# A change to a kernel

A Trainium2 kernel in raw Bass. Each change is traced through the code before it is run; then its result is given, and at the end why.

## The inputs

From the reference program:

~~~python
kernel_name = 'mk_decoder_preln_d1_seqx_r8_6490e1'
~~~

The reference program's inputs, by name, type and shape:

~~~text
x: float32 [16, 128, 256]
ctx_512: float32 [16, 128, 64]
L0_attn_Wr: float32 [256, 256]
L0_attn_br: float32 [256]
L0_attn_Wk: float32 [256, 256]
L0_attn_bk: float32 [256]
L0_attn_Wv: float32 [256, 256]
L0_attn_bv: float32 [256]
L0_attn_Wg: float32 [256, 256]
L0_attn_bg: float32 [256]
L0_attn_Wo: float32 [256, 256]
L0_attn_bo: float32 [256]
L0_attn_ln_g: float32 [256]
L0_attn_ln_b: float32 [256]
L0_attn_maa_k: float32 [256]
L0_attn_maa_v: float32 [256]
L0_attn_maa_r: float32 [256]
L0_attn_maa_g: float32 [256]
L0_attn_time_decay: float32 [32]
L0_attn_time_faaaa: float32 [32]
L0_xattn_Wq: float32 [256, 256]
L0_xattn_Wkv_expand: float32 [512, 64]
L0_xattn_Wout: float32 [256, 256]
L0_ffn_router_w: float32 [8, 256]
L0_ffn_w_gate: float32 [8, 256, 176]
L0_ffn_w_up: float32 [8, 256, 176]
L0_ffn_w_down: float32 [8, 176, 256]
L0_ffn_sw_gate: float32 [256, 704]
L0_ffn_sw_up: float32 [256, 704]
L0_ffn_sw_down: float32 [704, 256]
L0_ffn_shared_gate_w: float32 [256]
~~~

## The kernel

This version passes the check below. Parts that the changes do not touch are left out, as marked.

~~~python
from contextlib import ExitStack
import concourse.bass as bass
from concourse import mybir
F32 = mybir.dt.float32
F32R = mybir.dt.float32r
BF16 = mybir.dt.bfloat16
I32 = mybir.dt.int32
ALU = mybir.AluOpType
ACT = mybir.ActivationFunctionType
AX = mybir.AxisListType.X
P = 128
NEG = -1.0e30
def decoder_layer(nc, x, ctx_in, Wr, br, Wk, bk, Wv, bv, Wg, bg, Wo, bo, ln_g, ln_b,
                  maa_k, maa_v, maa_r, maa_g, time_decay, time_faaaa, Wq, Wkv, Wout,
                  router_w, w_gate, w_up, w_down, sw_gate, sw_up, sw_down, shared_gate_w, out):
    B, T, C = x.shape
    H = time_decay.shape[0]
    N = C // H
    L = ctx_in.shape[2]
    XH = 16
    XD = C // XH
    E, _, I = w_gate.shape
    SI = sw_gate.shape[1]
    KC = C // P
    GB = 4
    NG = B // GB
    GT = GB * T
    HT = GT // 2
    NR = E * I
    NF = NR + SI
    FB = -(-NF // P)
    FP = FB * P
    FN = 2 * FB
    TICKS = FN + 2
    LN_EPS = 1e-5
    GN_EPS = 1e-5 * 64
    assert T == P and KC == 2 and GT == 512 and N == 8 and XD == 16 and NF - (FB - 1) * P == 64
    es = ExitStack()
    with es:
        def sb(name, shape, dt):
            return es.enter_context(nc.sbuf_tensor(name, shape, dt))
        def sb_with_view(name, view, shape):
            at = -(-nc.sbuf_base // 32) * 32
            t = sb(name, shape, F32R)
            return t, nc.alloc_sbuf_tensor_at(view, shape, F32, offset=at)
        def sem(name):
            return es.enter_context(nc.semaphore(name))
        ident = sb("ident", [P, P], F32)
        identb = sb("identb", [P, P], BF16)
# ... lines 50 to 60 left out
        maskS = sb("maskS", [P, P], BF16)
# ... lines 62 to 67 left out
        BR, BK, BG, LNG, LNB, MR, MK, MV, MG = range(9)
# ... lines 69 to 78 left out
        CWS = 3
# ... lines 80 to 89 left out
        A = sb("A", [P, 10240], F32)
# ... lines 91 to 94 left out
        XX = A[:, 2048:3072].rearrange("p (k b t) -> p k b t", k=KC, b=GB)
        vt = tokx
        gact = A[:, 3072:4096].rearrange("p (k n) -> p k n", k=KC)
        VW = 4 * N
# ... lines 99 to 104 left out
        att = A[:, R2:R2 + 4096].rearrange("p (s n) -> p s n", s=8)
        kbd = A[:, R2:R2 + 2048].rearrange("p (m w t) -> p m w t", m=KC, w=2)
        xvp = A[:, R2 + 2048:R2 + 4096].rearrange("p (b h n) -> p b h n", b=GB, h=XH)
        QT = GT // 2
        ysb = rT
        def y_part_of(e):
            return A[:, e * QT:(e + 1) * QT]
        cT = A[:, 1024:1024 + HT]
        gn_var = A[:, 1024 + GT:1024 + GT + P]
        gn_y = A[:, 1024 + GT + P:1024 + GT + 2 * P]
        gn_t = A[:, 1024 + GT + 2 * P:1024 + GT + 3 * P]
        tok1 = A[:, 0:1024].rearrange("p (b c) -> p b c", b=GB)
        xT1 = A[:, 1024:2048].rearrange("p (k n) -> p k n", k=KC)
        qT = A[:, 5120:6144].rearrange("p (m t) -> p m t", m=KC)
        pex = A[:, 0:2048].rearrange("p (i n) -> p i n", i=4)
        yT = gact
        pex2 = pexB[:].rearrange("p z k n -> p (z k) n")
        bonus = pexB[:].rearrange("p z k n -> p (z k n)").rearrange("p (h t) -> p h t", h=H // 2)
        def score_base(g, b):
            return 4 * (b % 2) if g == 0 else 0
        def weights_of(g, b):
            return pex2 if g == 0 and b % 2 else pex
        def attend_bank(g, b):
            return score_base(g, b) if g == 0 else 4
        SWAP = list(range(XD, 2 * XD)) + list(range(XD))
        def attend_released(g, b):
            return (o_taken, (g - 1) * 4 + b) if g else (yT_ready, b)
        tok2 = A[:, 5120:6144].rearrange("p (b c) -> p b c", b=GB)
        S = sb("S", [P, 400], F32)
        taken = [0]
        def small(n, w):
            taken[0] += n * w
            return S[:, taken[0] - n * w:taken[0]].rearrange("p (n w) -> p n w", n=n)
        lg = small(GB, E + 2)
        r_m = small(4, GB)
        r_a, r_o1, r_o2, r_l2 = (small(GB, E) for _ in range(4))
        r_z, r_e, r_d, r_w = (small(GB, 2) for _ in range(4))
        cw = small(GB, E + 1)
        lgT = S[:, 64:64 + P]
        assert taken[0] <= 256 + 32
        y_sq = S[:, 0:QT]
        rec = S[:, 0:QT]
        spare = S[:, 288:289]
        td = S[:, 320:320 + H]
        tf = S[:, 352:352 + H]
        dist = A[:, R2 + 3656:R2 + 3656 + P]
# ... lines 151 to 153 left out
        cwD = nc.dram_tensor("cw_rows", (NG, E + 1, GT), F32, kind="Internal").ap()
        PSB = es.enter_context(nc.psum_tensor("bank", [P, 8, 512], F32))
        PS = [PSB[:, i, :] for i in range(8)]
# ... lines 157 to 225 left out
        q_ready = sem("q_ready")
        x_scored = sem("x_scored")
# ... lines 228 to 249 left out
        r_step = sem("r_step")
        r_exp = sem("r_exp")
        cw_ready = sem("cw_ready")
        cw_turned = sem("cw_turned")
        cwT_ready = sem("cwT_ready")
        cw_out = sem("cw_out")
        cwb_in = [sem(f"cwb_in{s}") for s in range(CWS)]
        last_cwb_in = [sem(f"last_cwb_in{s}") for s in range(8)]
        gu_ready = sem("gu_ready")
        silu_done = sem("silu_done")
        gu_used = sem("gu_used")
        h_scaled = sem("h_scaled")
        h_hi = sem("h_hi")
        h_lo = sem("h_lo")
        down_done = sem("down_done")
        x3_ready = sem("x3_ready")
        out_done = sem("out_done")
        R_EXP = 14
        R_STEPS = 20
        GN_STEPS = 13
        HEADVAR_MADE = 2 + 1 + 3
        CONSTS = HEADVAR_MADE + 1 + 3 * GB + 2 + 2 + E + 9 + 3
        block = es.enter_context(nc.Block())
        sq = [Wr, Wk, Wv, Wg, Wo, Wq, Wout]
        W_V, W_O, W_Q, W_OUT, W_KV, W_RT = 2, 4, 5, 6, 7, 8
        sq_raw = [rawS[:].rearrange("p j c -> p (j c)")[:, n * 512:(n + 1) * 512].rearrange("p (o i) -> p o i", o=KC) for n in range(7)]
        flatS = rawS[:].rearrange("p j c -> p (j c)")
        kv_raw = flatS[:, 3584:4096].rearrange("p (o d l) -> p o d l", o=4, d=2)
        rw_raw = flatS[0:E + 2, 4096:4096 + C]
        W_BANK = [0, 1, 5, 6, 7, 0, 1, 6, 7]
        W_SINCE = {W_Q: 0, W_OUT: 1, W_KV: 3, W_RT: W_O}
        W_EARLY = 4
        SCORE_BANKS = [0, 1, 2, 3, 5, 6, 7]
        def taken_by_act(n):
            return n + 1 if n < W_V else n
        wd = w_down.rearrange("e i h -> (e i) h")
        RB = NR // P
        SB = SI // P
        NU = (FB - 1) * P
        FW = [(wGh, wGl, rawG, 0, FP), (wGh, wGl, rawG, 1, FP), (wUh, wUl, rawU, 0, NU), (wUh, wUl, rawU, 1, NU)]
        FD = [(0, 6), (6, RB), (RB, RB + SB)]
        NFW = len(FW) + len(FD) + 1
        def split_part(n, pool_side):
            if n < 4:
                hi, lo, raw, k, width = FW[n]
                w = slice(FCUT, width) if pool_side else slice(0, FCUT)
                return hi[:, k, w], lo[:, k, w], raw[:, k, w]
            if n < 7:
                j0, j1 = FD[n - 4]
                cut = j0 + 2 * (j1 - j0) // 3
                w = slice(cut, j1) if pool_side else slice(j0, cut)
                return wDh[:, w, :], wDl[:, w, :], rawD[:, w, :]
            return wDh[0:64, FB - 1, :], wDl[0:64, FB - 1, :], rawD[0:64, FB - 1, :]
        FCUT = 2 * NF // 3
        def packed(n):
            return n % FB == FB - 1
        def hidden(n):
            return slice(0, P // 2) if packed(n) else slice(0, P)
        def up_part(bank, n):
            return bank[P // 2:P, 0:HT] if packed(n) else bank[:, HT:GT]
        def split_hi(n):
            if n < 4:
                hi, lo, raw, k, width = FW[n]
                return hi[:, k, 0:width], raw[:, k, 0:width]
            if n < 7:
                j0, j1 = FD[n - 4]
                return wDh[:, j0:j1, :], rawD[:, j0:j1, :]
            return wDh[0:64, FB - 1, :], rawD[0:64, FB - 1, :]
        def expert_rows(j):
            cuts = sorted({j * P, min((j + 1) * P, NF)} | {n * I for n in range(1, E + 1) if j * P < n * I < (j + 1) * P})
            return [(a - j * P, b - j * P, min(a // I, E)) for a, b in zip(cuts, cuts[1:])]
        def cw_bank(g):
            return 6 if g + 1 < NG else 1
        CW_DMAS = [len(expert_rows(n % FB)) for n in range(FN)]
        def cwb_landed(g, n):
            c = g * FN + n
            return 16 * sum(CW_DMAS[m % FN] for m in range(c % CWS, c + 1, CWS))
        LAST_C = (NG - 1) * FN
        AHEAD = 10
        SILU_AHEAD = 8
        LAST_BANKS = [5, 6, 2, 3, 4]
        LAST_HB, LAST_HT, LAST_CW = 12, 6, 8
        hb_last = A[:, R2:R2 + LAST_HB * HT].rearrange("p (s n) -> p s n", s=LAST_HB)
        cwb_last = A[:, LAST_HT * 2 * HT:LAST_HT * 2 * HT + LAST_CW * HT].rearrange("p (s n) -> p s n", s=LAST_CW)
        def last_cwb_landed(n):
            return 16 * sum(CW_DMAS[m] for m in range(n % LAST_CW, n + 1, LAST_CW))
        POINTS = ["n0", "n1", "n2", "n3", "n4", "n5"] + [f"x{b}{p}" for b in range(GB) for p in "abc"] + ["y0", "r0", "r1", "r2", "r3"]
        COUNT = dict(n0=1, n1=2, n2=2, n3=2, n4=1, n5=1, y0=2, r0=2, r1=1, r2=1, r3=1)
# ... lines 338 to 341 left out
        def ticks_at(g, point):
            first = sum(COUNT[p] for p in POINTS[:POINTS.index(point)])
            return range(first, first + COUNT[point])
        SPLIT_AT_END = dict(act=("y0",) + tuple(f"x{b}b" for b in range(GB)), pool=("n2", "y0") + tuple(f"x{b}b" for b in range(GB)))
        def split_late(engine, g, n):
            return 1 <= n <= FN and not any(n - 1 == ticks_at(g, p)[-1] for p in SPLIT_AT_END[engine])
        HIGH_AT = dict(n1=(3, 4), n2=(5, 6, 7))
        LOW_AT = dict(n5=(1, 2, 3), x0a=(0, 4, 5), r2=(6, 7))
        LOW_POOL_AT = dict(n5=(3,), x1c=(4,), x3c=(5, 6))
        @block.sync
        def _(sp):
# ... lines 353 to 362 left out
            sp.dma_start(rw_raw[0:E, :], router_w).then_inc(w_in[W_RT], 16)
            sp.dma_start(rw_raw[E:E + 1, :], shared_gate_w.unsqueeze(0)).then_inc(w_in[W_RT], 16)
            for n, v in ((LNG, ln_g), (LNB, ln_b)):
                with nc.allow_non_contiguous_dma(reason="256 values"):
# ... lines 367 to 383 left out
            def ffn_tick(f, n):
# ... lines 385 to 391 left out
                for half, when in ((0, FB + 8), (1, TICKS - 1)):
                    if n == when:
                        sp.wait_ge(x3_ready, f * 2 + half + 1)
                        bs = slice(f * GB + 2 * half, f * GB + 2 * half + 2)
                        sp.dma_start(out[bs].rearrange("b t c -> t b c"), res[:, f % 2, 2 * half:2 * half + 2, :]).then_inc(out_done, 16)
            def point(g, name):
                if g:
                    for n in ticks_at(g, name):
                        ffn_tick(g - 1, n)
# ... lines 401 to 421 left out
            for n in range(FN):
                if n >= LAST_CW:
                    sp.wait_ge(h_scaled, LAST_C + n - LAST_CW + 1)
                for a, b, e in expert_rows(n % FB):
                    hs = slice((n // FB) * HT, (n // FB + 1) * HT)
                    sp.dma_start(cwb_last[a:b, n % LAST_CW, :], cwD[NG - 1, e, hs].partition_broadcast(b - a)).then_inc(last_cwb_in[n % LAST_CW], 16)
                if n == FN - 1:
                    for half in range(2):
                        sp.wait_ge(x3_ready, (NG - 1) * 2 + half + 1)
                        bs = slice((NG - 1) * GB + 2 * half, (NG - 1) * GB + 2 * half + 2)
                        sp.dma_start(out[bs].rearrange("b t c -> t b c"), res[:, (NG - 1) % 2, 2 * half:2 * half + 2, :]).then_inc(out_done, 16)
            sp.wait_ge(out_done, 32 * NG)
        @block.gpsimd
        def _(pool):
            done = [0]
            def made(ins):
                done[0] += 1
                ins.then_inc(consts, 1)
                pool.wait_ge(consts, done[0])
            made(pool.memset(ident[:], 0.0))
            made(pool.affine_select(out=ident[:], in_=ident[:], compare_op=ALU.not_equal, fill=1.0, base=0,
                                    pattern=[[-1, P]], channel_multiplier=1))
            pool.sem_inc(ident_made, 1)
            pool.iota(dist, pattern=[[1, P]], base=-1, channel_multiplier=-1,
                      allow_small_or_imprecise_dtypes=True).then_inc(dist_made, 1)
            pool.wait_ge(dist_made, 1)
            pool.tensor_scalar(dist, dist, 0.0, None, ALU.max).then_inc(dist_made, 1)
            made(pool.memset(mhalf[:], -0.5))
            made(pool.memset(headvar[:], 1.0 / N))
            for base, sign in ((0, 1), (N - 1, -1)):
                made(pool.affine_select(out=headvar[:], in_=headvar[:], compare_op=ALU.is_ge, fill=0.0, base=base,
                                        pattern=[[sign * P, KC], [-sign * N, H]], channel_multiplier=sign))
            assert done[0] == HEADVAR_MADE, done[0]
            made(pool.memset(vpad, 0.0))
            VPAD_MADE = done[0]
            made(pool.memset(identb[:], 0.0))
            made(pool.affine_select(out=identb[:], in_=identb[:], compare_op=ALU.not_equal, fill=1.0, base=0,
                                    pattern=[[-1, P]], channel_multiplier=1))
            made(pool.memset(maskS[:], 0.0))
            made(pool.affine_select(out=maskS[:], in_=maskS[:], compare_op=ALU.is_ge, fill=NEG, base=0,
                                    pattern=[[-1, P]], channel_multiplier=1))
            made(pool.memset(onesp[:], 0.0))
            for w in range(2):
                made(pool.memset(onesp[:, w, XD * w:XD * w + XD], 1.0))
            for n in range(E):
                made(pool.memset(rev[:, n:n + 1], float(E - n)))
            def layer_rstd(s, g):
                i = 0 if s == 0 else 1
                pool.wait_ge(ln_var[s], g + 1)
                pool.tensor_tensor(rstd[:, i, :], ve[:, i, :], mhalf[:], ALU.pow).then_inc(ln_rstd[s], 1)
            layer_rstd(0, 0)
            def zero_edge(g):
                if g:
                    pool.wait_ge(t_ready, g * 16)
                pool.memset(xnT[:, :, :, 0:1], 0.0).then_inc(edge_zero, 1)
            zero_edge(0)
            def receptance(g, u):
                m, b = u // 4, u % 4
                if b == 0:
                    pool.wait_ge(r_ready, g * 2 + m + 1)
                if u == 0:
                    pool.wait_ge(mask_cols, 1)
                    if g:
                        pool.wait_ge(xn_turned[2], g * 4)
                if u >= 2:
                    pool.wait_ge(s_ready, g * 32 + 4 * (u - 1))
                pool.tensor_tensor(rbd[:, u % 2, :, :], rT[:, m, b * T:(b + 1) * T].unsqueeze(1).to_broadcast([P, 4, T]),
                                   mcol[:].unsqueeze(2).to_broadcast([P, 4, T]), ALU.mult).then_inc(rbd_ready, 1)
            for b in range(GB):
                rows = headsel[32 * b:32 * b + 32]
                made(pool.memset(rows, 1.0))
                for base, sign in ((0, 1), (N - 1, -1)):
                    made(pool.affine_select(out=rows, in_=rows, compare_op=ALU.is_ge, fill=0.0, base=base,
                                            pattern=[[sign * P, KC], [sign, P]], channel_multiplier=-sign * N))
            made(pool.memset(selc[:], 0.0))
            for base in range(0, -P, -XH):
                made(pool.affine_select(out=selc[:], in_=selc[:], compare_op=ALU.not_equal, fill=1.0, base=base,
                                        pattern=[[-1, XH]], channel_multiplier=1))
            assert done[0] == CONSTS, done[0]
            def decay_cut_half(n):
                hs = slice(n * H // 2, (n + 1) * H // 2)
                pool.wait_ge(decay_exp, n + 1)
                pool.affine_select(out=decay[:, hs, :], in_=decay[:, hs, :], compare_op=ALU.is_gt, fill=0.0, base=0,
                                   pattern=[[0, H // 2], [1, P]], channel_multiplier=-1).then_inc(decay_cut, 1)
            def diagonal(n):
                hs = slice(H // 2 + n * H // 4, H // 2 + (n + 1) * H // 4)
                pool.wait_ge(decay_cut, 2)
                pool.wait_ge(bonus_made, n + 1)
                pool.tensor_tensor(decay[:, hs, :], decay[:, hs, :], bonus[:, n * H // 4:(n + 1) * H // 4, :], ALU.add).then_inc(decay_high, 1)
# ... lines 511 to 514 left out
            def low_part(f, n):
                c = f * FN + n
                pool.wait_ge(h_hi, c + 1)
                hr = hidden(n)
                pool.tensor_tensor(hT[hr, c % 2, 1, :], hb[hr, c % 2, :], hT[hr, c % 2, 0, :].bitcast(F32),
                                   ALU.subtract).then_inc(h_lo, 1)
            def ffn_tick(f, n):
                if split_late("pool", f + 1, n):
                    low_part(f, n - 1)
                if n < FN:
                    c = f * FN + n
                    pool.wait_ge(gu_used, c + 1)
                    pool.wait_ge(cwb_in[c % CWS], cwb_landed(f, n))
                    hr = hidden(n)
                    pool.tensor_tensor(hb[hr, c % 2, :], hb[hr, c % 2, :], cwb[hr, c % CWS, :], ALU.mult).then_inc(h_scaled, 1)
            def split_low(n):
                pool.wait_ge(f_hi, n + 1)
                hi, lo, raw = split_part(n, True)
                pool.tensor_tensor(lo, raw, hi.bitcast(F32), ALU.subtract).then_inc(f_lo[1], 1)
            def point(g, name):
                if g:
                    for n in ticks_at(g, name):
                        ffn_tick(g - 1, n)
                    if name in SPLIT_AT_END["pool"]:
                        low_part(g - 1, n)
                else:
                    for n in LOW_POOL_AT.get(name, ()):
                        if name == "n5":
                            pool.wait_ge(xn_ready[1], GB)
                        split_low(n)
            for g in range(NG):
# ... lines 546 to 555 left out
                pool.wait_ge(xres_in, g * 16 + 16)
                pool.tensor_tensor(res[:, g % 2], res[:, g % 2], boB[:].unsqueeze(1).to_broadcast([P, GB, C]), ALU.add).then_inc(xbo_ready, 1)
                point(g, "n0")
                pool.wait_ge(y_part, g * 8 + 8)
# ... lines 560 to 570 left out
                for b in range(GB):
                    point(g, f"x{b}a")
                    point(g, f"x{b}b")
                    for i in range(4):
                        pool.wait_ge(p_exp, g * 16 + 4 * b + i + 1)
                        e3 = weights_of(g, b)[:, i, :].rearrange("p (h t) -> p h t", h=4)
                        pool.affine_select(out=e3, in_=e3, compare_op=ALU.is_ge, fill=0.0, base=0,
                                           pattern=[[0, 4], [1, T]], channel_multiplier=-1).then_inc(p_ready, 1)
                    if b == 0 and g + 1 < NG:
                        layer_rstd(0, g + 1)
# ... lines 581 to 590 left out
            def scale_last(n):
                hr = hidden(n)
                h = hb_last[hr, n % LAST_HB, :]
                pool.wait_ge(gu_used, LAST_C + n + 1)
                pool.wait_ge(last_cwb_in[n % LAST_CW], last_cwb_landed(n))
                pool.tensor_tensor(h, h, cwb_last[hr, n % LAST_CW, :], ALU.mult).then_inc(h_scaled, 1)
# ... lines 597 to 606 left out
        def _(act):
# ... lines 608 to 611 left out
            def take_weight(n, dst):
                act.wait_ge(w_tp, n + 1)
                act.activation(dst, PS[W_BANK[n]][:, :].rearrange("p (i o) -> p i o", i=KC), ACT.Copy).then_inc(w_taken, 1)
# ... lines 615 to 617 left out
            def mixed_input(g):
                act.wait_ge(xn_turned[0], g * 4 + 4)
                act.wait_ge(edge_zero, g + 1)
                act.activation(xnT[:, 0, :, 1:T + 1], PS[2][:, :].rearrange("p (b t) -> p b t", b=GB), ACT.Copy).then_inc(xnT_act, 1)
            def take_rk(g, key):
                if g == 0 and not key:
                    act.wait_ge(row_in, 16 * 8)
                for m in range(2) if not key else ():
                    act.wait_ge(proj_done, g * 8 + m + 1)
                    act.activation(rT[:, m, :], PS[4 if m == 0 else 2][:, :], ACT.Identity, bias=cols[:, BR, m:m + 1]).then_inc(r_ready, 1)
                for m in range(2) if key else ():
                    act.wait_ge(proj_done, g * 8 + 2 + m + 1)
                    act.activation(kT[:, m, :], PS[3 + m][:, :], ACT.Identity, bias=cols[:, BK, m:m + 1]).then_inc(k_ready, 1)
            def take_g(g):
                for m in range(2):
                    act.wait_ge(proj_done, g * 8 + 6 + m + 1)
                    act.activation(gact[:, m, :], PS[4 if m == 0 else 2][:, :], ACT.Silu, bias=cols[:, BG, m:m + 1]).then_inc(g_ready, 1)
            def pad_v(g, u):
                half, b = u // 4, u % 4
                if u == 0:
                    act.wait_ge(v_ready, g * 2 + 2)
                    if g == 0:
                        act.wait_ge(consts, HEADVAR_MADE + 1)
                if u >= 2:
                    act.wait_ge(y_part, g * 8 + u - 1)
                act.activation(vpad[:, u % 2, :].rearrange("p (h n) -> p h n", n=VW)[:, :, 0:N],
                               vt[:, b, half * P:(half + 1) * P].rearrange("p (h n) -> p h n", n=N), ACT.Copy).then_inc(vpad_ready, 1)
            def take_y(g, e):
                act.wait_ge(y_part, g * 8 + 2 * (e + 1))
                if e:
                    act.wait_ge(var_done, g * 4 + e)
                act.activation(y_part_of(e), PS[4][:, 0:QT], ACT.Copy).then_inc(y_copied, 1)
                act.activation(y_sq, PS[4][:, 0:QT], ACT.Square).then_inc(y_squared, 1)
            def high_part(f, n):
                c = f * FN + n
                act.wait_ge(h_scaled, c + 1)
                if c >= 2:
                    act.wait_ge(down_done, c - 1)
                act.activation(hT[hidden(n), c % 2, 0, :], hb[hidden(n), c % 2, :], ACT.Copy).then_inc(h_hi, 1)
            def ffn_tick(f, n):
                if split_late("act", f + 1, n):
                    high_part(f, n - 1)
                if n < FN:
                    c = f * FN + n
                    act.wait_ge(gu_ready, c + 1)
                    if c >= 2:
                        act.wait_ge(h_lo, c - 1)
                    act.activation(hb[hidden(n), c % 2, :], PS[5 + c % 2][hidden(n), 0:HT], ACT.Silu).then_inc(silu_done, 1)
            def silu_last(n):
                act.wait_ge(gu_ready, LAST_C + n + 1)
                if n >= LAST_HB:
                    act.wait_ge(h_lo, LAST_C + n - LAST_HB + 1)
                act.activation(hb_last[hidden(n), n % LAST_HB, :], PS[LAST_BANKS[n % 5]][hidden(n), 0:HT], ACT.Silu).then_inc(silu_done, 1)
            def split_high(n):
                act.wait_ge(f_in[n], 48 if n < 2 else 32 if n < 4 else 16)
                if n == 4:
                    act.wait_ge(w_tp, 9)
                hi, raw = split_hi(n)
                act.activation(hi, raw, ACT.Copy).then_inc(f_hi, 1)
            def point(g, name):
                if g:
                    for n in ticks_at(g, name):
                        ffn_tick(g - 1, n)
                    if name in SPLIT_AT_END["act"]:
                        if name[0] == "x":
                            act.activation(spare, mhalf[:, 0:1], ACT.Exp).then_inc(exp_table, 1)
                        high_part(g - 1, n)
                else:
                    for n in HIGH_AT.get(name, ()):
                        split_high(n)
            def decay_powers(n):
                if n == 0:
                    act.wait_ge(td_neg, 1)
                    act.wait_ge(dist_made, 2)
                for h in range(n * H // 2, (n + 1) * H // 2):
                    last = act.activation(decay[:, h, :], dist, ACT.Exp, scale=td[:, h:h + 1])
                last.then_inc(decay_exp, 1)
            def bonus_half(n):
                if n == 0:
                    act.wait_ge(row_in, 16 * 8)
                for h in range(n * H // 4, (n + 1) * H // 4):
                    last = act.activation(bonus[:, h, :], ident[:], ACT.Copy, scale=tf[:, H // 2 + h:H // 2 + h + 1])
                last.then_inc(bonus_made, 1)
# ... lines 701 to 713 left out
            for g in range(NG):
# ... lines 715 to 744 left out
                for m in range(2):
                    act.wait_ge(qp_ready, g * 2 + m + 1)
                    act.activation(qT[:, m, :], PS[3 + m][:, :], ACT.Copy, scale=float(XD) ** -0.5).then_inc(q_ready, 1)
                if g == 0:
                    act.activation(spare, mhalf[:, 0:1], ACT.Exp).then_inc(exp_table, 1)
                def take_maxima(b):
                    act.wait_ge(nm_turned, g * 4 + b + 1)
                    act.activation(nmT[:], PS[score_base(g, b)].bitcast(BF16)[:, 0:P], ACT.Copy).then_inc(nmT_ready, 1)
                def exponentials(b, banks):
                    for i in banks:
                        act.wait_ge(t_ready, g * 16 + 4 * b + i + 1)
                        if i == 0 and b and g:
                            act.wait_ge(o_part, g * 4 + b)
                        elif i == 0 and b >= 2:
                            act.wait_ge(o_part, g * 4 + b - 1)
                        act.activation(weights_of(g, b)[:, i, :], PS[score_base(g, b) + i][:, :], ACT.Exp).then_inc(p_exp, 1)
                def first_heads(b):
                    act.wait_ge(o_part, g * 4 + b + 1)
                    if b:
                        act.wait_ge(yT_ready, g * 4 + b)
                    src = PS[4][:, 0:2 * P]
                    act.activation(rec, src, ACT.Copy, scale=xcol[:, 1:2]).then_inc(o_copied, 1)
                    act.activation(yT[:, :, b * T:(b + 1) * T], src.rearrange("p (m t) -> p m t", m=KC), ACT.Copy, scale=xcol[:, 0:1]).then_inc(o_copied, 1)
# ... lines 768 to 821 left out
        def _(pe):
            mm = nc.tensor.matmul
            def turn_weight(n):
# ... lines 825 to 840 left out
                last.then_inc(w_tp, 1)
            def turn_norm(s, g, src, bank):
                for b in range(GB):
                    pe.wait_ge(xn_ready[s], g * 4 + b + 1)
                    for k in range(KC):
                        last = nc.tensor.transpose(PS[bank + k][:, b * T:(b + 1) * T], src[:, b, k * P:(k + 1) * P], ident[:])
                    last.then_inc(xn_turned[s], 1)
            def idle_product(n, bank, early=False):
                for _ in range(n):
                    if early:
                        mm(PS[bank][:, 0:P], ident[:], ident[:], start=True, stop=True)
                    else:
                        mm(PS[bank][:, :], identb[:], identb[:].unsqueeze(1).to_broadcast([P, 4, P]), start=True, stop=True)
            RING = [4, 2, 3]
            def project(g, i):
                for m in range(2):
# ... lines 857 to 876 left out
                    last.then_inc(proj_done, 1)
            def three(out_ap, wh, wl, xh, xl, start, stop, skip=False):
                mm(out_ap, wh, xh, start=start, stop=False, skip_group_check=skip)
                mm(out_ap, wh, xl, start=False, stop=False, skip_group_check=skip)
                return mm(out_ap, wl, xh, start=False, stop=stop, skip_group_check=skip)
# ... lines 882 to 918 left out
            def ffn_tick(f, n):
                if n < FN:
                    gate_up(f, n)
                if 2 <= n < FN + 2:
                    down(f, n - 2)
            def point(g, name):
                if g:
                    for n in ticks_at(g, name):
                        ffn_tick(g - 1, n)
# ... lines 928 to 943 left out
            for g in range(NG):
                def scores(u):
# ... lines 946 to 954 left out
                    for i in range(4):
# ... lines 956 to 964 left out
                        rows = slice(32 * i, 32 * i + 32)
                        mm(PS[SCORE_BANKS[n % 7]][:, :], kT[rows, m, t], rbd[rows, u % 2, :, :], start=True, stop=True).then_inc(s_ready, 1)
                def mixed(u):
                    b, e = u % 4, u // 2
                    if u % 2 == 0 and e:
                        pe.wait_ge(y_squared, g * 4 + e)
                    pe.wait_ge(vpad_ready, g * 8 + u + 1)
                    pe.wait_ge(pt_ready, g * 32 + 4 * u + 4)
                    for j in range(4):
                        for i in range(4):
                            a = (4 * i + j) * VW - j * N
                            last = mm(PS[4][32 * i:32 * i + 32, (b % 2) * T:(b % 2 + 1) * T], vpad[:, u % 2, a:a + VW],
                                      att[:, (u % 2) * 4 + i, j * T:(j + 1) * T], start=j == 0, stop=j == 3, skip_group_check=True)
                    last.then_inc(y_part, 1)
                def variance(e):
                    m, pair = e // 2, e % 2
                    pe.wait_ge(y_squared, g * 4 + e + 1)
                    for q in range(2):
                        b = 2 * pair + q
                        last = mm(PS[4][32 * b:32 * b + 32, (2 + m) * P:(3 + m) * P], headvar[:, m, :], y_sq[:, q * T:(q + 1) * T],
                                  start=True, stop=True, skip_group_check=True)
                    last.then_inc(var_done, 1)
# ... lines 987 to 1002 left out
                for m in range(2):
                    for e in range(2):
                        rows = slice(L * e, L * e + L)
                        mm(PS[1 + e][:, m * HT:(m + 1) * HT], wK[rows, m * P:(m + 1) * P], cT[rows, :], start=m == 0, stop=True,
                           skip_group_check=True).then_inc(kp_ready, 1)
                for q in range(2):
                    for e in range(2):
# ... lines 1010 to 1015 left out
                if g == 0:
                    pe.wait_ge(consts, CONSTS)
                    idle_product(10, 7)
                if g:
# ... lines 1020 to 1033 left out
                def out_projection(src, ready, w, banks, done):
                    for q in range(2):
                        for k in range(KC):
# ... lines 1037 to 1042 left out
                            for b in range(2):
                                t = slice((2 * q + b) * T, (2 * q + b + 1) * T)
                                last = mm(PS[banks[q]][:, b * C:(b + 1) * C], src[:, k, t], w[:, k, :], start=k == 0 and b == 0,
                                          stop=k == 1, skip_group_check=True)
                        last.then_inc(done, 1)
                out_projection(gact, [(y_gated, g * 2 + 1), (y_gated, g * 2 + 2)], wO, (4, 0), wo_ready)
# ... lines 1049 to 1052 left out
                turn_norm(1, g, tok1, 1)
                point(g, "n5")
                pe.wait_ge(xT1_act, g + 1)
                pe.wait_ge(xT1_dve, g + 1)
                for m in range(2):
                    if m == 1:
                        pe.wait_ge(x1_ready, g * 2 + 1)
                    for k in range(KC):
                        last = mm(PS[3 + m][:, :], wX[:, 0, k, m * P:(m + 1) * P], xT1[:, k, :], start=k == 0, stop=k == 1)
                    last.then_inc(qp_ready, 1)
                def query_scores(b):
                    t = slice(b * T, (b + 1) * T)
                    for i in range(4):
                        if g == 0 and b >= 2:
                            pe.wait_ge(p_exp, g * 16 + 4 * (b - 2) + i + 1)
                            if i == 0:
                                pe.wait_ge(*attend_released(g, b - 1))
                        elif g == 0 and b == 1 and i == 0:
                            pe.wait_ge(q_ready, g * 2 + 2)
                        elif g and b:
                            pe.wait_ge(p_exp, g * 16 + 4 * (b - 1) + i + 1)
                        mm(PS[score_base(g, b) + i][:, :], identb[:], maskS[:].unsqueeze(1).to_broadcast([P, 4, P]), start=True, stop=False,
                           skip_group_check=True)
                        if b == 0 and i == 2:
                            pe.wait_ge(q_ready, g * 2 + 2)
                    for m in range(2):
                        for i in range(4):
                            rows = slice(32 * i, 32 * i + 32)
                            mm(PS[score_base(g, b) + i][:, m * 2 * P:(m + 1) * 2 * P], qT[rows, m, t], kbd[rows, m, :, t], start=False, stop=True,
                               skip_group_check=True).then_inc(x_scored, 1)
                def turn_maxima(b):
                    pe.wait_ge(nm_ready, g * 4 + b + 1)
                    nc.tensor.transpose(PS[score_base(g, b)].bitcast(BF16)[:, 0:P], nm2[:].rearrange("p r z h -> p (r z h)"),
                                        identb[:]).then_inc(nm_turned, 1)
                def key_scores(b):
                    t = slice(b * T, (b + 1) * T)
                    pe.wait_ge(nmT_ready, g * 4 + b + 1)
                    for h in range(4):
                        for i in range(4):
                            rows = slice(32 * i, 32 * i + 32)
                            mm(PS[score_base(g, b) + i][:, h * T:(h + 1) * T], selc[rows, 4 * i + h:4 * i + h + 1].to_broadcast([32, P]), nmT[rows, :],
                               start=h == 0, stop=False, skip_group_check=True)
                    for h in range(4):
                        for i in range(4):
                            rows = slice(32 * i, 32 * i + 32)
                            last = mm(PS[score_base(g, b) + i][:, h * T:(h + 1) * T], kbd[rows, h // 2, h % 2, t], qT[rows, h // 2, t], start=False, stop=True,
                                      skip_group_check=True)
                            if h == 3:
                                last.then_inc(t_ready, 1)
                def attend(b):
                    pe.wait_ge(p_ready, g * 16 + 4 * b + 4)
                    if b and g:
                        pe.wait_ge(*attend_released(g, b))
                    if g:
                        for m in range(2):
                            for w in range(2):
                                for i in range(4):
                                    a = (2 * w + m) * T
                                    last = mm(PS[4][32 * i:32 * i + 32, a:a + T], xvp[:, b, 8 * m + 2 * i + w, :],
                                              pex[:, i, (2 * m + w) * T:(2 * m + w + 1) * T], start=True, stop=True, skip_group_check=True)
                        last.then_inc(o_part, 1)
                        return
                    for m in range(2):
                        for s in range(2):
                            for w in range(2):
                                for i in range(4):
                                    v = xvp[:, b, 8 * m + 2 * i + w, :] if s == 0 else onesp[:, w, :]
                                    a = (2 * s + m) * T
                                    last = mm(PS[attend_bank(g, b)][32 * i:32 * i + 32, a:a + T], v, weights_of(g, b)[:, i, (2 * m + w) * T:(2 * m + w + 1) * T],
                                              start=w == 0, stop=w == 1, skip_group_check=True)
                    last.then_inc(o_part, 1)
# ... lines 1124 to 1200 left out
        def _(dve):
            tt, ts, stt = nc.vector.tensor_tensor, nc.vector.tensor_scalar, nc.vector.scalar_tensor_tensor
            def pair(bank):
                return bank[:, :].rearrange("p (b c) -> p b c", b=2)
            def half_stats(s, src, q):
                i = 0 if s == 0 else 1
                for b in (2 * q, 2 * q + 1):
                    nc.vector.bn_stats(st[:, i, b, :], src[:, b, :]).then_inc(ln_stats[s], 1)
            def half_means(s, g, q):
                i = 0 if s == 0 else 1
                dve.wait_ge(ln_stats[s], g * 4 + 2 * q + 2)
                for b in (2 * q, 2 * q + 1):
                    nc.vector.bn_aggr(mv[:, i, b, :], st[:, i, b, :]).then_inc(ln_mean[s], 1)
                if q:
                    dve.wait_ge(ln_mean[s], g * 4 + GB)
                    ts(ve[:, i, :], mv[:, i, :, 1], LN_EPS, None, ALU.add).then_inc(ln_var[s], 1)
            def layer_stats(s, g, src):
                i = 0 if s == 0 else 1
                for b in range(GB):
                    nc.vector.bn_stats(st[:, i, b, :], src[:, b, :]).then_inc(ln_stats[s], 1)
                dve.wait_ge(ln_stats[s], g * 4 + GB)
                for b in range(GB):
                    nc.vector.bn_aggr(mv[:, i, b, :], st[:, i, b, :]).then_inc(ln_mean[s], 1)
                dve.wait_ge(ln_mean[s], g * 4 + GB)
                ts(ve[:, i, :], mv[:, i, :, 1], LN_EPS, None, ALU.add).then_inc(ln_var[s], 1)
            def layer_apply(s, g, src, dst, batches=range(GB)):
                i = 0 if s == 0 else 1
                dve.wait_ge(ln_rstd[s], g + 1)
                for b in batches:
                    ts(dst[:, b, :], src[:, b, :], mv[:, i, b, 0:1], rstd[:, i, b:b + 1], ALU.subtract, ALU.mult).then_inc(xn_ready[s], 1)
            nc.vector.memset(rw_raw, 0.0).then_inc(rw_zero, 1)
            dve.wait_ge(consts, HEADVAR_MADE)
            nc.vector.tensor_reduce(mcol[:], headvar[:, 0, 0:P // N].rearrange("p (q j) -> p j q", j=4), AX, ALU.add).then_inc(head_step, 1)
            dve.wait_ge(head_step, 1)
# ... lines 1235 to 1247 left out
            dve.wait_ge(head_step, 3)
            tt(bv_head, bv_head, b_mean.unsqueeze(2).to_broadcast([P, H, N]), ALU.subtract).then_inc(head_step, 1)
            def input_differences(g):
                dve.wait_ge(xn_turned[0], g * 4 + 4)
                dve.wait_ge(edge_zero, g + 1)
                nc.vector.tensor_copy(xnT[:, 1, :, 1:T + 1], PS[3][:, :].rearrange("p (b t) -> p b t", b=GB)).then_inc(xnT_dve, 1)
                dve.wait_ge(xnT_act, g + 1)
                tt(XX[:, 0], xnT[:, 0, :, 0:T], xnT[:, 0, :, 1:T + 1], ALU.subtract).then_inc(xx_ready, 1)
                dve.wait_ge(xnT_dve, g + 1)
                tt(XX[:, 1], xnT[:, 1, :, 0:T], xnT[:, 1, :, 1:T + 1], ALU.subtract).then_inc(xx_ready, 1)
            def mixed_input(g, c):
                i, k = c // 2, c % 2
                if c < 2:
                    dve.wait_ge(xx_ready, g * 2 + c + 1)
                if c >= 4:
                    dve.wait_ge(proj_done, g * 8 + 2 * (i - 2) + 2)
                stt(xm[:, c % 4, :].rearrange("p (b t) -> p b t", b=GB), XX[:, k], cols[:, MR + i, k:k + 1],
                    xnT[:, k, :, 1:T + 1], ALU.mult, ALU.add).then_inc(xm_ready, 1)
            def take_v(g):
                for q in range(2):
                    dve.wait_ge(proj_done, g * 8 + 4 + q + 1)
                    if q == 0:
                        dve.wait_ge(xm_ready, g * 8 + 8)
                        if g == 0:
                            dve.wait_ge(head_step, 4)
                    tt(vt[:, 2 * q:2 * q + 2, :], pair(PS[2 if q == 0 else 3]), bvB[:].unsqueeze(1).to_broadcast([P, 2, C]),
                       ALU.add).then_inc(v_ready, 1)
# ... lines 1275 to 1296 left out
            def ffn_tick(f, n):
                if n - 2 in (FB - 1, FN - 1):
                    half = (n - 2) // FB
                    dve.wait_ge(down_done, f * FN + (half + 1) * FB)
                    r = res[:, f % 2, 2 * half:2 * half + 2, :]
                    tt(r, pair(PS[7]), r, ALU.add).then_inc(x3_ready, 1)
                if n < FN:
                    c = f * FN + n
                    dve.wait_ge(silu_done, c + 1)
                    h = hb[hidden(n), c % 2, :]
                    tt(h, h, up_part(PS[5 + c % 2], n), ALU.mult).then_inc(gu_used, 1)
            def point(g, name):
                if g:
                    for n in ticks_at(g, name):
                        ffn_tick(g - 1, n)
                else:
                    for n in LOW_AT.get(name, ()):
                        dve.wait_ge(f_hi, n + 1)
                        hi, lo, raw = split_part(n, False)
                        tt(lo, raw, hi.bitcast(F32), ALU.subtract).then_inc(f_lo[0], 1)
            for g in range(NG):
                X = res[:, g % 2]
                def weigh(u, i):
                    first = 16 * (u // 4) + 4 * i
                    if g == 0 and i == 0 and u % 4 == 0:
                        dve.wait_ge(*((decay_low, H // 2) if u == 0 else (decay_high, 2)))
                    if u == 1 and i == 2 and g:
                        dve.wait_ge(cw_out, 16 * g)
                    dve.wait_ge(s_ready, g * 32 + 4 * u + i + 1)
                    if u >= 2 and i == 0:
                        dve.wait_ge(y_part, g * 8 + u - 1)
                    tt(att[:, (u % 2) * 4 + i, :].rearrange("p (j t) -> p j t", j=4),
                       PS[SCORE_BANKS[(4 * u + i) % 7]][:, :].rearrange("p (j t) -> p j t", j=4),
                       decay[:, first:first + 4, :], ALU.mult).then_inc(pt_ready, 1)
# ... lines 1331 to 1357 left out
                def take_values():
                    dve.wait_ge(xvp_rest, g * 2 + 2)
                    for e in range(2):
                        dve.wait_ge(vp_ready, g * 2 + e + 1)
                        for w in range(2):
                            src = PS[3 if e == 0 else 0][:, :].rearrange("p (b h w d) -> p b h w d", b=2, w=2, d=XD)
                            dst = xvp[:, e:GB:2].rearrange("p b (h w) n -> p b h w n", w=2)
                            nc.vector.tensor_copy(dst[:, :, :, w, XD * w:XD * w + XD], src[:, :, :, w, :]).then_inc(xvp_ready, 1)
# ... lines 1366 to 1374 left out
                    stt(y3, y3, cols[:, LNG, m:m + 1], PSB[:, 0 if g else 4:GB if g else 8, m * P:(m + 1) * P], ALU.mult, ALU.mult).then_inc(y_normed, 1)
                for m in range(2):
                    dve.wait_ge(y_normed, g * 2 + m + 1)
                    stt(gact[:, m, :], ysb[:, m, :], cols[:, LNB, m:m + 1], gact[:, m, :], ALU.add, ALU.mult).then_inc(y_gated, 1)
                if g == 0:
                    take_values()
                point(g, "n2")
                dve.wait_ge(xbo_ready, g + 1)
                for q in range(2):
                    dve.wait_ge(wo_ready, g * 2 + q + 1)
                    tt(X[:, 2 * q:2 * q + 2, :], pair(PS[4 if q == 0 else 0]), X[:, 2 * q:2 * q + 2, :], ALU.add).then_inc(x1_ready, 1)
                    dve.wait_ge(x1_ready, g * 2 + q + 1)
                    half_stats(1, X, q)
                    half_means(1, g, q)
                point(g, "n3")
                layer_apply(1, g, X, tok1)
                point(g, "n4")
                dve.wait_ge(xn_turned[1], g * 4 + 4)
                nc.vector.tensor_copy(xT1[:, 1, :], PS[2][:, :]).then_inc(xT1_dve, 1)
                point(g, "n5")
                def maxima(b):
                    dve.wait_ge(x_scored, g * 32 + 8 * b + 8)
                    if b:
                        dve.wait_ge(nm_ready, g * 4 + b)
                    nc.vector.tensor_reduce(nm[:].rearrange("p (i h) -> p i h", i=4), PSB[:, score_base(g, b):score_base(g, b) + 4, :].rearrange("p i (h t) -> p i h t", h=4),
                                            AX, ALU.max, negate=True).then_inc(max_ready, 1)
                    dve.wait_ge(max_ready, g * 4 + b + 1)
                    if g or b:
                        dve.wait_ge(nm_turned, g * 4 + b)
                    nm4 = nm[:].unsqueeze(1).to_broadcast([P, 4, XH])
                    nc.vector.tensor_copy(nm2[:, :, 0, :], nm4).then_inc(nm_hi, 1)
                    dve.wait_ge(nm_hi, g * 4 + b + 1)
                    tt(nm2[:, :, 1, :], nm4, nm2[:, :, 0, :], ALU.subtract).then_inc(nm_ready, 1)
                def attended(b):
                    dve.wait_ge(o_part, g * 4 + b + 1)
                    if b:
                        dve.wait_ge(yT_ready, g * 4 + b)
                    nc.vector.reciprocal(rec, PS[attend_bank(g, b)][:, 2 * P:4 * P]).then_inc(rec_ready, 1)
                    dve.wait_ge(rec_ready, g * 4 + b + 1)
                    tt(yT[:, :, b * T:(b + 1) * T], PS[attend_bank(g, b)][:, 0:2 * P].rearrange("p (m t) -> p m t", m=KC),
                       rec.rearrange("p (m t) -> p m t", m=KC), ALU.mult).then_inc(yT_ready, 1)
                def second_heads(b):
                    src, y3 = PS[4][:, 2 * P:4 * P], yT[:, :, b * T:(b + 1) * T]
                    dve.wait_ge(o_copied, ((g - 1) * 4 + b) * 2 + 2)
                    stt(rec, src, xcol[:, 0:1], rec, ALU.mult, ALU.add).then_inc(sums_ready, 1)
                    stt(y3, src.rearrange("p (m t) -> p m t", m=KC), xcol[:, 1:2], y3, ALU.mult, ALU.add).then_inc(o_taken, 1)
                def normalised(b):
                    n, y3 = (g - 1) * 4 + b + 1, yT[:, :, b * T:(b + 1) * T]
                    dve.wait_ge(sums_ready, n)
                    nc.vector.reciprocal(rec, rec).then_inc(rec_ready, 1)
                    dve.wait_ge(rec_ready, g * 4 + b + 1)
                    nc.vector.stream_shuffle(rec, rec, SWAP).then_inc(rec_swapped, 1)
                    dve.wait_ge(rec_swapped, n)
                    dve.wait_ge(o_taken, n)
                    tt(y3, y3, rec.rearrange("p (m t) -> p m t", m=KC), ALU.mult).then_inc(yT_ready, 1)
# ... lines 1430 to 1466 left out
                for q in range(2):
                    dve.wait_ge(wout_ready, g * 2 + q + 1)
                    tt(X[:, 2 * q:2 * q + 2, :], pair(PS[q]), X[:, 2 * q:2 * q + 2, :], ALU.add).then_inc(x2_ready, 1)
                    dve.wait_ge(x2_ready, g * 2 + q + 1)
                    half_stats(2, X, q)
# ... lines 1472 to 1494 left out
                def step(ins):
                    steps[0] += 1
                    ins.then_inc(r_step, 1)
                    dve.wait_ge(r_step, g * R_STEPS + steps[0])
                def over(a, n):
                    return a.unsqueeze(2).to_broadcast([P, GB, n])
# ... lines 1501 to 1526 left out
            def product_last(n):
                dve.wait_ge(silu_done, LAST_C + n + 1)
                h = hb_last[hidden(n), n % LAST_HB, :]
                tt(h, h, up_part(PS[LAST_BANKS[n % 5]], n), ALU.mult).then_inc(gu_used, 1)
            def residual_last(half):
                dve.wait_ge(down_done, LAST_C + (half + 1) * FB)
                r = res[:, (NG - 1) % 2, 2 * half:2 * half + 2, :]
                tt(r, pair(PS[7]), r, ALU.add).then_inc(x3_ready, 1)
            for n in range(FN):
                product_last(n)
# ... lines 1537 to 1540 left out
INPUTS = ['x', 'ctx_512', 'L0_attn_Wr', 'L0_attn_br', 'L0_attn_Wk', 'L0_attn_bk', 'L0_attn_Wv', 'L0_attn_bv', 'L0_attn_Wg',
# ... lines 1542 to 1545 left out
def kernel(**inputs):
# ... lines 1547 to 1551 left out
    for name in INPUTS:
        a = np.ascontiguousarray(inputs[name])
        arrays[f"in_{name}"] = a
        args.append(nc.dram_tensor(f"in_{name}", a.shape, mybir.dt.from_np(a.dtype), kind="ExternalInput").ap())
    shape = inputs['x'].shape
    args.append(nc.dram_tensor("out_x", shape, F32, kind="ExternalOutput").ap())
# ... lines 1558 to 1561 left out
~~~

## The check

Each version is built for the chip and then run in the instruction-level simulator with its race detector on. The run must end, and the outputs must be finite and agree with the reference within bounds. A version can fail by a data race, a semaphore race, a deadlock, NaN or inf, wrong values, a read of memory that it has not written, or a refusal by the build. The simulator fills memory that was never written with NaN and refuses most reads of bytes that still belong to an earlier tile.

## Change 1, to the kernel above

~~~diff
--- before.py
+++ after.py
@@ -126,6 +126,7 @@
             return pex2 if g == 0 and b % 2 else pex
         def attend_bank(g, b):
             return score_base(g, b) if g == 0 else 4
+        lo_half, hi_half = slice(0, P // 2), slice(P // 2, P)
         SWAP = list(range(XD, 2 * XD)) + list(range(XD))
         def attend_released(g, b):
             return (o_taken, (g - 1) * 4 + b) if g else (yT_ready, b)
@@ -268,7 +269,7 @@
         R_STEPS = 20
         GN_STEPS = 13
         HEADVAR_MADE = 2 + 1 + 3
-        CONSTS = HEADVAR_MADE + 1 + 3 * GB + 2 + 2 + E + 9 + 3
+        CONSTS = HEADVAR_MADE + 1 + 1 + 3 * GB + 2 + 2 + E + 9 + 3
         block = es.enter_context(nc.Block())
         sq = [Wr, Wk, Wv, Wg, Wo, Wq, Wout]
         W_V, W_O, W_Q, W_OUT, W_KV, W_RT = 2, 4, 5, 6, 7, 8
@@ -459,7 +460,8 @@
                                     pattern=[[-1, P]], channel_multiplier=1))
             made(pool.memset(maskS[:], 0.0))
             made(pool.affine_select(out=maskS[:], in_=maskS[:], compare_op=ALU.is_ge, fill=NEG, base=0,
-                                    pattern=[[-1, P]], channel_multiplier=1))
+                                    pattern=[[1, P]], channel_multiplier=-1))
+            made(pool.memset(maskS[0:P // 2, P // 2:P], NEG))
             made(pool.memset(onesp[:], 0.0))
             for w in range(2):
                 made(pool.memset(onesp[:, w, XD * w:XD * w + XD], 1.0))
@@ -1071,15 +1073,20 @@
                             pe.wait_ge(q_ready, g * 2 + 2)
                         elif g and b:
                             pe.wait_ge(p_exp, g * 16 + 4 * (b - 1) + i + 1)
-                        mm(PS[score_base(g, b) + i][:, :], identb[:], maskS[:].unsqueeze(1).to_broadcast([P, 4, P]), start=True, stop=False,
-                           skip_group_check=True)
-                        if b == 0 and i == 2:
-                            pe.wait_ge(q_ready, g * 2 + 2)
+                    if b == 0:
+                        pe.wait_ge(q_ready, g * 2 + 2)
                     for m in range(2):
                         for i in range(4):
                             rows = slice(32 * i, 32 * i + 32)
-                            mm(PS[score_base(g, b) + i][:, m * 2 * P:(m + 1) * 2 * P], qT[rows, m, t], kbd[rows, m, :, t], start=False, stop=True,
-                               skip_group_check=True).then_inc(x_scored, 1)
+                            mm(PS[score_base(g, b) + i][:, m * 2 * P:(m + 1) * 2 * P], qT[rows, m, t], kbd[rows, m, :, t], start=m == 0, stop=False,
+                               skip_group_check=True)
+                    for pair in (0, 2):
+                        tiles = [(pair + e, half, half, half, half) for e in range(2) for half in (lo_half, hi_half)]
+                        tiles += [(pair, lo_half, hi_half, hi_half, lo_half), (pair + 1, lo_half, hi_half, lo_half, hi_half)]
+                        for i, q, keys, rows, block in tiles:
+                            bank = PS[score_base(g, b) + i].rearrange("p (h k) -> p h k", h=4)
+                            mm(bank[q, :, keys], maskS[rows, block], identb[rows, rows].unsqueeze(1).to_broadcast([64, 4, 64]),
+                               start=False, stop=True, skip_group_check=True).then_inc(x_scored, 1)
                 def turn_maxima(b):
                     pe.wait_ge(nm_ready, g * 4 + b + 1)
                     nc.tensor.transpose(PS[score_base(g, b)].bitcast(BF16)[:, 0:P], nm2[:].rearrange("p r z h -> p (r z h)"),
@@ -1393,7 +1400,7 @@
                 nc.vector.tensor_copy(xT1[:, 1, :], PS[2][:, :]).then_inc(xT1_dve, 1)
                 point(g, "n5")
                 def maxima(b):
-                    dve.wait_ge(x_scored, g * 32 + 8 * b + 8)
+                    dve.wait_ge(x_scored, g * 48 + 12 * b + 12)
                     if b:
                         dve.wait_ge(nm_ready, g * 4 + b)
                     nc.vector.tensor_reduce(nm[:].rearrange("p (i h) -> p i h", i=4), PSB[:, score_base(g, b):score_base(g, b) + 4, :].rearrange("p i (h t) -> p i h t", h=4),
~~~

### Trace

1. The diff, hunk by hunk.
 - `lo_half, hi_half`: two new slices, 0:64 and 64:128.
 - `CONSTS`: one more.
 - Pool constants: the `affine_select` on `maskS` has its signs swapped, and a new `memset` covers `maskS[0:64, 64:128]`.
 - `query_scores`: the full mask product per bank goes. The `q_ready` wait for b == 0 moves after the wait loop. The q·k products now start the bank, and twelve 64x64 mask products follow, each incrementing `x_scored`.
 - `maxima`: the wait becomes `g * 48 + 12 * b + 12`.

2. Contents of `maskS`. The old predicate is p - j >= 0, so NEG stood where j > p, read as [query, key]. The new predicate is j - p >= 0, so NEG stands where p > j. The `memset` then makes rows 0:64, columns 64:128 NEG as well. Both passes go through `made`, which waits on `consts` after each instruction. The `memset` therefore comes after the select even across Q7 cores, which Pool program order alone would not ensure.

3. Does each product write the right mask? A matmul gives lhsT.T @ rhs, so out[m, n] = sum over r of `maskS[rows r, block m]` times `identb[rows r, rows n]`. `identb[rows, rows]` is a diagonal block, hence an identity, so out[m, n] = maskS[rows n, block m].
 - Diagonal tile, half = lo: NEG where key n > query m. Correct.
 - Diagonal tile, half = hi: maskS[64+n, 64+m], NEG where n > m. Correct.
 - (pair, lo, hi, rows hi, block lo): maskS[64+n, m], and 64+n > m always, so all NEG. Correct for queries 0:64 against keys 64:128.
 - (pair+1, lo, hi, rows lo, block hi): maskS[n, 64+m], the block that the new `memset` fills, all NEG. Correct.
 - Queries 64:128 against keys 0:64 get nothing, which is causal.
 All four banks are covered: pair 0 takes i = 0 and 1, pair 2 takes i = 2 and 3. `rearrange("p (h k) -> p h k", h=4)` with `[q, :, keys]` covers all four heads in each.

4. Do the accumulate bits hold? For bank i, m = 0 has start=True with 128 output partitions, so the whole bank's bits are cleared in all four quadrants and columns 0:256 are written. m = 1 has start=False on columns 256:512, whose bits are clear, so it overwrites old data. The mask products then find every bit set and add. A score plus about -1e30 is the same masked value as before, and 0 times -1e30 is 0, so no NaN arises. These are TensorE writes throughout, so no engine-seeded data is involved.

5. Stop flags: the quarter with hi queries and lo keys never gets stop=True now. Could the read in `maxima` be wrong? The Trainium skill's PSUM page says `last_mm` has no observable effect and that a synchronised read of a partial sum is allowed. Each of these products also carries `skip_group_check=True`. What the builder checks beyond this is not stated, so a small doubt remains.

6. Counts. Products per b: two pairs times (4 + 2) tiles = 12, and 48 per g. At g=0, b=0 the wait is 12; b=3: 48; g=1, b=0: 60. The PE has made exactly 12, 48 and 60 by then. The q·k products have no increment of their own, but matmuls complete in program order, so the twelfth mask completion covers them. A waiter on `x_scored` among the left-out lines cannot be ruled out; every printed one is scaled.

7. `consts`. Walking the Pool code: vpad 1, identb 2, maskS now 3, onesp 3, rev E, headsel 3*GB, selc 1 + 8 = 9. The sum past HEADVAR_MADE is 1 + 3*GB + 5 + E + 9 + 3, and the new expression 1 + 1 + 3*GB + 2 + 2 + E + 9 + 3 is equal to it. The assert holds. `HEADVAR_MADE + 1` in `pad_v` still names vpad, which is set before the masks. PE waits for `consts` at `CONSTS` in g == 0 before any printed use of `maskS`.

8. Waits around the banks. For g=0, b=0 the first write now follows `q_ready` 2, later than before, so banks 3 and 4 have been read. For g=0, b=1 that wait stays in the loop. For g=0, b=2 the loop waits for `p_exp` 1..4 and `yT_ready` 1, and all writes follow. For g=1, b=1 it waits for `p_exp` up to 20. For g=1, b=0 the `q_ready` wait now precedes banks 0, 1 and 2 too. No bank is written earlier relative to a wait. Can the later writes deadlock? The removed mask products carried no increment, and the q·k products already stood behind the same waits. No cycle is added.

9. TensorE row tiles sharing a bank: the riskiest place. Per pair the order is A (bank 0, rows lo, partitions lo), B (bank 0, hi, hi), C (bank 1, lo, lo), D (bank 1, hi, hi), E (bank 0, rows hi, partitions lo), F (bank 1, rows lo, partitions lo).
 - A with B: different row tiles in one bank, but in different column tiles, hence quadrants 0-1 against 2-3. The skill records the measured collision for one bank × quadrant, and says column tiles may share a bank on disjoint partitions. It also quotes a broader warning against different row tiles in one bank, so some risk stays.
 - A with E: same quadrants, different row tiles. C uses A's array tile and must follow A's stream; starts are in program order, so E starts after C, hence after A.
 - C with F: same array tile, serial. D with F: different quadrants. C with E: banks 1 and 0.
 - q·k into bank 0 uses rows 0:32; B uses rows 64:128, which the later i=2 and i=3 products occupied, so B starts behind them and behind i=0. Bank 1's D and bank 2's A' come later still.
 No same-quadrant overlap follows.

10. Legality. K = 64 and M = 64 at starts 0 or 64 for operands and output alike; lhsT and rhs share `rows`. The output has 4 x 64 = 256 columns in one bank. The `memset` is a Pool SBUF write from partition 0. The broadcast shape [64, 4, 64] matches the output.

11. Names. `block`, `pair`, `rows` and `bank` are bound inside `query_scores`, so the outer `block` used for engine sections is not rebound. `half` lives in a comprehension. `lo_half` and `hi_half` are defined in the enclosing function before the call.

12. Weighing. Mask orientation, bits, counts and waits all close. The riskiest new access is E, adding into bank and quadrants that A wrote from another row tile; program-order starts behind C close it. Left over are the A/B bank sharing under a strict checker, the missing stop on one quarter, and unseen users of `maskS` or `x_scored`. The forecast is a pass.

Verdict before the run: it passes the check (chance of passing: 82 in 100).

### Result

The version failed with a data race.

~~~text
PsumBankConflict: PSUM bank conflict (core 0): PE WRITE(bank) and the earlier PE WRITE(bank) both use PSUM bank 0, partitions 0-31, and nothing orders them: the earlier instruction is PE instruction #333 and engine PE is only synchronized with PE instructions through #324. PSUM collision: two Tensor Engine matmuls from different row tiles (stationary operands at SBUF partitions 0 and 64, tiling mode 64x64) write the same PSUM bank quadrant (partitions 0-63 and 0-63) without ordering. The PE array runs different row tiles of one tiling mode concurrently; on trn2 this is NRT error 1004 (PSUM_COLLISION) at 4 or more fp32 columns per matmul and silently wrong sums at 1-2 columns.
Prior Instruction I-3377 :  PE Matmult out=[dt.float32@bank_set:[[4096, 64], [128, 4], [1, 64]]] in=[dt.bfloat16@identb_set:[[128, 64], [0, 4], [1, 64]], dt.bfloat16@maskS_set:[[128, 64], [1, 64]]] start_tensor_calc=False stop_tensor_calc=True tile_size=(64, 64) tile_position=(0, 0)  update:S[x_scored]++1
Current Instruction I-3381 :  PE Matmult out=[dt.float32@bank_set+64:[[4096, 64], [128, 4], [1, 64]]] in=[dt.bfloat16@identb_set+8256:[[128, 64], [0, 4], [1, 64]], dt.bfloat16@maskS_set+8192:[[128, 64], [1, 64]]] start_tensor_calc=False stop_tensor_calc=True tile_size=(64, 64) tile_position=(64, 0)  update:S[x_scored]++1
~~~

## Trying a fix

The earlier instruction is the first mask product: bank 0, partitions 0-63, stationary `maskS[0:64, 0:64]`, tile (0, 0). The current one is the fifth, `(pair, lo_half, hi_half, hi_half, lo_half)`: stationary `maskS[64:128, 0:64]`, same bank and partitions, tile (64, 0). PE is synchronized only through #324 while the earlier product is #333, and the two products between bring no wait. Step 9 trusted issue order, which does not keep two row tiles apart. The `tiles +=` line set this off; with pair 2 it repeats in bank 2. A repair needs a wait, an explicit drain or one row tile of that mode per bank quadrant. `maskS[0:64, 64:128]` is already all NEG, and the next bank takes its rectangle from it, so both banks can use it and need no wait. The diagonal tiles use separate quadrants.

~~~diff
--- before.py
+++ after.py
@@ -1083,5 +1083,5 @@
                     for pair in (0, 2):
                         tiles = [(pair + e, half, half, half, half) for e in range(2) for half in (lo_half, hi_half)]
-                        tiles += [(pair, lo_half, hi_half, hi_half, lo_half), (pair + 1, lo_half, hi_half, lo_half, hi_half)]
+                        tiles += [(pair + e, lo_half, hi_half, lo_half, hi_half) for e in range(2)]
                         for i, q, keys, rows, block in tiles:
                             bank = PS[score_base(g, b) + i].rearrange("p (h k) -> p h k", h=4)
~~~

Every 64x64 product on partitions 0-63 now has its stationary operand at partition 0, and every one on partitions 64-127 has it at 64, so no quadrant sees two row tiles of that mode. The rectangle still receives NEG from the `memset` block. Twelve increments per batch remain. The risks left are the quarter that never gets stop=True, the q·k products without an increment, and left-out users; each seems small. Chance of passing: 86 in 100.

The patched version passed the check.

The run confirms that one row tile of the 64x64 mode per bank quadrant satisfies the race check and keeps the values; no version ran on a chip. The patch cures the fault without a wait. It gives up the second row tile for the rectangles: both now use rows 0:64. One correction: "the two products between bring no wait" should say three, since the conflict is between the first and the fifth product.

## Why change 1 failed

The Trainium skill's PSUM page decides the case: different row tiles may not access one bank at the same time, software has to synchronise them, and the collision was measured per bank × quadrant.

Before the change, the mask product used all 128 rows, and each bank `score_base(g, b) + i` then took its products from `32 * i` alone, so it met one row tile of each tiling mode. Whether this pair would overlap on a chip is unclear, since the third product reuses the first one's array tile in between (not run).

The trace in hindsight. Step 9 found the exact pair, "A with E: same quadrants, different row tiles", and then dismissed it: "starts are in program order, so E starts after C, hence after A". The order of starts is no synchronisation between row tiles, and neither is a third matmul on A's array tile. "No same-quadrant overlap follows" was therefore unsupported, and step 12 repeated it. Listing `rows` against `i` and `q` in `tiles` would have shown one bank half fed from both row halves.

Step 9's doubt about A with B, and step 5's about the missing stop, both apply to the patched version too, and the check accepted them there. The mask values, bits and counts of steps 2 to 4, 6 and 7 recount correctly for the version that failed.

To carry over. When a matmul is split into row tiles, list for each PSUM bank and 32-partition quadrant the contraction rows that write it. Two different row tiles of one tiling mode there need a wait or an explicit drain between them, and program order or an intervening matmul should not be taken for one.
